# A change to a kernel

A Trainium2 kernel in raw Bass. Each change is traced through the code before it is run; then its result is given, and at the end why.

## The inputs

From the reference program:

~~~python
kernel_name = 'mk_gnn_resnorm_d4_gnn_r8_4a4dd9'
~~~

The reference program's inputs, by name, type and shape:

~~~text
x: float32 [6250, 128]
src: int32 [106250]
dst: int32 [106250]
edge_attr_64: float32 [106250, 64]
node_vec: float32 [6250]
L0_gnn_Wrel1: float32 [512, 128]
L0_gnn_brel1: float32 [512]
L0_gnn_Wroot1: float32 [512, 128]
L0_gnn_g1: float32 [512]
L0_gnn_b1: float32 [512]
L0_gnn_Wrel2: float32 [512, 512]
L0_gnn_brel2: float32 [512]
L0_gnn_Wroot2: float32 [512, 512]
L0_gnn_g2: float32 [512]
L0_gnn_b2: float32 [512]
L0_gnn_Wcls: float32 [128, 512]
L0_gnn_bcls: float32 [128]
L1_gnn_W1: float32 [128, 128]
L1_gnn_b1: float32 [128]
L1_gnn_W2: float32 [128, 128]
L3_gnn_Wl: float32 [128, 128]
L3_gnn_bl: float32 [128]
L3_gnn_Wr: float32 [128, 128]
L3_gnn_br: float32 [128]
L3_gnn_We: float32 [64, 128]
L3_gnn_att: float32 [4, 32]
L3_gnn_bias_out: float32 [128]
L3_gnn_gn_weight: float32 [128]
L3_gnn_gn_bias: float32 [128]
L3_gnn_gn_mean_scale: float32 [128]
~~~

## The kernel

This version passes the check below. Parts that the changes do not touch are left out, as marked.

~~~python
import concourse.bass as bass
from concourse import mybir
from contextlib import ExitStack
F32 = mybir.dt.float32
BF16 = mybir.dt.bfloat16
I32 = mybir.dt.int32
ALU = mybir.AluOpType
ACT = mybir.ActivationFunctionType
AX = mybir.AxisListType
N = 6250
E = 106250
F = 128
DH = 512
DE = 64
HEADS = 4
C = F // HEADS
FN = F + 1
FH = F + HEADS
P = 128
NT = -(-N // P)
NTP = NT + NT % 2
# ... lines 22 to 25 left out
U = 16
# ... lines 27 to 36 left out
BLK = TURNS3
HJ = HEADS * BLK
LEN = U3 * P
FX = F + 2 * HEADS + DE
# ... lines 41 to 45 left out
EPS = 1e-5
W = 2 * F + 1
def wait(eng, sem, value):
    if isinstance(value, int) and value <= 0:
        return
    eng.wait_ge(sem, value)
def turns(eng, body, n, last=0):
    body(0)
    with eng.Fori(1, n) as it:
        body(it)
class Memory:
    def __init__(self, nc, ctx):
        self.nc, self.ctx, self.sems = nc, ctx, []
# ... lines 59 to 63 left out
    def sb(self, name, shape, dt=F32):
        return self.ctx.enter_context(self.nc.sbuf_tensor(name, shape, dt))
    def bank(self, name):
        return self.ctx.enter_context(self.nc.psum_tensor(name, [P, 512], F32))
    def sem(self, name):
        self.sems.append(self.nc.alloc_semaphore(name))
        return self.sems[-1]
# ... lines 71 to 74 left out
def prepare(nc, g, a):
    with ExitStack() as ctx:
# ... lines 77 to 102 left out
        s_x = m.sem("s_x")
# ... lines 104 to 119 left out
        with nc.Block() as block:
            @block.gpsimd
            def _(p):
# ... lines 123 to 138 left out
                p.affine_select(out=g.ident[:, :], in_=g.ident[:, :], compare_op=ALU.not_equal, fill=1.0,
                                base=0, pattern=[[-1, P]], channel_multiplier=1).then_inc(s_init, 1)
# ... lines 141 to 216 left out
                def link(ins):
                    step(ins)
                    v.wait_ge(s_v, done)
# ... lines 220 to 263 left out
def max_pass(nc, g, tag, table, acc, clear=False):
    with ExitStack() as ctx:
# ... lines 266 to 285 left out
        s_go = m.sem(f"s_go{tag}")
# ... lines 287 to 304 left out
        with nc.Block() as block:
# ... lines 306 to 324 left out
                def body(it):
                    for h in range(2):
                        if not isinstance(it, int):
                            s.wait_ge(s_run, it * NG - NG + 2 * h + 2)
                        rows = g.d0flat[bass.ds(it * (U * P) + h * (U * P // 2), U * P // 2)]
                        s.dma_start(reset[:, h, :], rows.partition_broadcast(P)).then_inc(s_rst[h], 16)
                    if clear:
                        s.dma_start(g.M[bass.ds(it * P, P), 0:NT * P], zero[:, :]).then_inc(s_clear, 16)
# ... lines 333 to 384 left out
                def body(it):
                    for q in range(NG):
                        G = it * NG + q
                        for lag, stage in ((3, select), (1, transposed), (2, back)):
                            if not (isinstance(it, int) and q < lag):
                                stage(G - lag, (q - lag) % NG)
# ... lines 391 to 399 left out
            def _(v):
# ... lines 401 to 421 left out
                def add(G, q, k, T):
                    if k == 0:
                        wait(v, s_sel, G + 1)
                    wait(v, s_acc, G * GS + k)
                    to = acc[:, bass.ds(T[k] * P, P)]
                    v.tensor_tensor(to, to, sel[q % 2][:, k * P:(k + 1) * P], ALU.add).then_inc(s_acc, 1)
# ... lines 428 to 444 left out
                def step(it, q, last=0):
# ... lines 446 to 448 left out
                    at = lambda lag: (G - lag, (q - lag) % NG)
# ... lines 450 to 453 left out
                    if new:
# ... lines 455 to 457 left out
                        T = tiles_of(G, tregs)
# ... lines 459 to 470 left out
                    if new:
# ... lines 472 to 475 left out
                        v.tensor_tensor(nd[:, :], posd[:, :], poss, ALU.subtract).then_inc(s_c, 1)
# ... lines 477 to 488 left out
                    if new:
                        v.wait_ge(s_c, G * NCH + 3)
                        v.reciprocal(wn[:, :], dz[:, :]).then_inc(s_c, 1)
# ... lines 492 to 494 left out
                    if new:
                        v.wait_ge(s_c, G * NCH + 4)
                        v.scalar_tensor_tensor(out=w2[:, q % 2, :], in0=nd[:, :], scalar=0.0, in1=wn[:, :],
                                               op0=ALU.is_equal, op1=ALU.subtract).then_inc(s_c, 1)
                def body(it):
                    for q in range(NG):
                        step(it, q)
# ... lines 502 to 506 left out
        self.sem, self.names = sem, names
    def value(self, it, name, j):
        return it * (2 * len(self.names)) + 2 * self.names.index(name) + j + 1
    def wait(self, eng, it, name, j):
        eng.wait_ge(self.sem, self.value(it, name, j))
class Chain:
    def __init__(self, eng, sem, it, per):
        self.eng, self.sem, self.base, self.per, self.n = eng, sem, it * per, per, 0
    def link(self, ins):
        self.n += 1
        ins.then_inc(self.sem, 1)
        self.eng.wait_ge(self.sem, self.base + self.n)
    def end(self):
        assert self.n == self.per, (self.n, self.per)
def nodes_layernorm(v, ch, x, tmp, mean, var, s_root):
    ch.link(v.tensor_reduce(mean, x, AX.X, ALU.add))
    ch.link(v.tensor_scalar(mean, mean, 1.0 / F, None, ALU.mult))
    ch.link(v.tensor_tensor(x, x, bc_last(mean, F), ALU.subtract))
    ch.link(v.tensor_tensor(tmp, x, x, ALU.mult))
    ch.link(v.tensor_reduce(var, tmp, AX.X, ALU.add))
    ch.link(v.tensor_scalar(var, var, 1.0 / F, EPS, ALU.mult, ALU.add))
    ready = ch.n
    v.wait_ge(s_root, 1)
    ch.link(v.reciprocal(var, var))
    ch.link(v.tensor_tensor(x, x, bc_last(var, F), ALU.mult))
    return ready
def root_of_variance(block, ready, s, var, s_root):
    @block.scalar
    def _(e):
        e.wait_ge(s, ready)
        e.activation(var[:, :], var[:, :], ACT.Sqrt).then_inc(s_root, 1)
HALF_TILES = NTP // 2
HT = -(-ET // NTP)
def layer0(nc, g, a, tag, first, second):
    both = first and second
    with ExitStack() as ctx:
        m = Memory(nc, ctx)
        KD = DH // P
        sb = lambda name, shape: m.sb(name + tag, shape)
# ... lines 546 to 549 left out
        w12 = sb("w12", [P, 2, F])
        vec = {n: sb(n, [P, DH]) for n in ("brel1", "g1", "b1", "brel2", "g2", "b2")}
        vec.update({n: sb(n, [P, F]) for n in ("bcls", "L1b1")})
        xs, xT = sb("xs", [P, 2, F]), sb("xT", [P, 2, P])
        low, finite = sb("low", [P, 2, P]), sb("finite", [P, 2, P])
        agg = sb("agg", [P, 2, P])
        h = [sb(f"h{i}", [P, 2, DH]) for i in range(2)]
        hT = [sb(f"hT{i}", [P, 2, DH]) for i in range(2)]
# ... lines 558 to 564 stand in the diff
        big = [m.bank(f"big{tag}{j}") for j in range(2)]
        small = [m.bank(f"small{tag}{j}") for j in range(2)]
        s_w = m.sem("s_w" + tag)
        s_load = [m.sem(f"s_load{tag}{j}") for j in range(2)]
        s_store = [m.sem(f"s_store{tag}{j}") for j in range(2)]
        s_chain = m.sem("s_chain" + tag)
        if both:
            keyb = g.posb[:, 0:2 * (HT + 2) * P].rearrange("p (i w) -> p i w", i=2)
# ... lines 573 to 580 left out
        s_go = m.sem("s_go" + tag)
        pe_names, act_names, dve_names = [], [], []
        if first:
            pe_names += ["xT", "h1", "h1T"]
            act_names += ["xs", "xT", "root1", "h1T"] + ([] if both else ["hr"])
            dve_names += ["agg", "var1", "h1"]
        if second:
            pe_names += ["h2", "h2T", "cls", "yT", "x12"]
            act_names += ["root2", "h2T", "rooty", "yT", "x2"]
            dve_names += ([] if both else ["agg2"]) + ["var2", "h2", "vary", "y", "x12"]
        pe = Events(m.sem("s_pe" + tag), pe_names)
        act = Events(m.sem("s_act" + tag), act_names)
        dve = Events(m.sem("s_dve" + tag), dve_names)
        LINKS = 2 * ((2 + 6) * first + 2 * (second and not both) + (6 + 6 + 1) * second)
# ... lines 595 to 601 left out
        with nc.Block() as block:
            if both:
                @block.gpsimd
                def _(p):
                    def body(it):
                        for i in range(2):
                            p.wait_ge(s_cv, (it * 2 + i + 1) * 4)
                            p.sem_inc(s_go, 1)
                            for k in range(HT):
                                p.indirect_dma_start(out=g.M.rearrange("d s -> (d s)").unsqueeze(1),
                                                     out_offset=bass.IndirectOffsetOnAxis(ap=place[:, i, k:k + 1], axis=0),
                                                     in_=cnt[:, i, k:k + 1], in_offset=None).then_inc(s_put[i], 16)
                    turns(p, body, HALF_TILES)
            @block.sync
            def _(s):
                for to, of in loads:
                    s.dma_start(to, of).then_inc(s_w, 16)
                def body(it):
                    if both:
                        for i in range(2):
                            if not isinstance(it, int):
# ... lines 623 to 625 left out
                    for j in range(2):
                        T = it * 2 + j
                        if first and not both:
                            act.wait(s, it, "h1T", j)
                            s.dma_start(g.hT[bass.ds(T * P, P), :], hT[0][:, j, :]).then_inc(s_store[j], 16)
                            act.wait(s, it, "hr", j)
                            for q in range(KD):
                                s.dma_start(g.hq[q][bass.ds(T * P, P), 0:F], hr[:, j, q * F:(q + 1) * F]
                                            ).then_inc(s_store[j], 16)
                        if second:
                            if not both:
                                if not isinstance(it, int):
                                    pe.wait(s, it - 1, "h2", j)
                                s.dma_start(hT[0][:, j, :], g.hT[bass.ds(T * P, P), :]).then_inc(s_load[j], 16)
# ... lines 640 to 646 stand in the diff
                turns(s, body, HALF_TILES)
                if both:
# ... lines 649 to 656 stand in the diff
                    for j in range(2):
                        dve.wait(s, it, name, j)
                        s.activation(root[:, i, j:j + 1], mv[:, i, j, 1:2], ACT.Sqrt).then_inc(act.sem, 1)
                def body(it):
                    J = range(2)
                    if first:
                        for j in J:
                            s.activation(xs[:, j, :], g.xflat[:, bass.ds((it * 2 + j) * F, F)], ACT.Copy
                                         ).then_inc(act.sem, 1)
                        for j in J:
                            pe.wait(s, it, "xT", j)
                            s.activation(xT[:, j, :], tr[j][:, 0:P], ACT.Copy).then_inc(act.sem, 1)
                        roots(it, "var1", 0)
                        for j in J:
                            pe.wait(s, it, "h1T", j)
                            if not both and not isinstance(it, int):
                                s.wait_ge(s_store[j], it * (16 * (1 + KD)))
                            s.activation(hT[0][:, j, :], tr[j][:, :], ACT.Relu).then_inc(act.sem, 1)
                        if not both:
# ... lines 676 to 678 left out
                    if second:
                        roots(it, "var2", 1)
                        for j in J:
                            pe.wait(s, it, "h2T", j)
                            s.activation(hT[1][:, j, :], tr[j][:, :], ACT.Relu).then_inc(act.sem, 1)
                        roots(it, "vary", 2)
                        for j in J:
                            pe.wait(s, it, "yT", j)
# ... lines 687 to 695 stand in the diff
                t.wait_ge(s_w, 16 * len(loads))
                def body(it):
                    J = range(2)
                    later = not isinstance(it, int)
                    if first:
                        for j in J:
                            act.wait(t, it, "xs", j)
                            if later and not both:
# ... lines 704 to 716 left out
                    if second:
                        for j in J:
                            if both:
# ... lines 720 to 723 left out
                            for k in range(KD):
                                ins = t.matmul(big[j][:, :], hT[0][:, j, k * P:(k + 1) * P], wroot2[:, k, :],
                                               start=k == 0, stop=both and k == KD - 1)
                            if not both:
# ... lines 728 to 736 left out
                        for j in J:
                            act.wait(t, it, "h2T", j)
                            if later:
                                act.wait(t, it - 1, "x2", j)
# ... lines 741 to 753 left out
            def _(v):
                v.wait_ge(s_w, 16 * len(loads))
                def body(it):
# ... lines 757 to 759 left out
                    def count(n):
                        if not both:
                            return
                        for c in range(counted[0], counted[0] + n):
# ... lines 764 to 773 left out
                            if k == HT - 1:
# ... lines 775 to 777 left out
                                at = bass.ds((it * 2 + i) * HT, HT)
# ... lines 779 to 781 left out
                                v.tensor_tensor(move[:, :], move[:, :], g.other[:, at], ALU.bitwise_and).then_inc(s_cv, 1)
                                v.wait_ge(s_cv, (it * 2 + i) * 4 + 3)
                                v.tensor_tensor(place[:, i, :], g.place[:, at], move[:, :], ALU.bitwise_xor).then_inc(s_cv, 1)
                        counted[0] += n
                    def stats(j, i, x):
                        ch.link(v.bn_stats(st[:, i, j, :], x))
                        v.sem_inc(s_go, 1)
                        ch.link(v.bn_aggr(mv[:, i, j, :], st[:, i, j, :]))
                        v.tensor_scalar(mv[:, i, j, 1:2], mv[:, i, j, 1:2], EPS, None, ALU.add).then_inc(dve.sem, 1)
                    def norm(j, i, x, root_of):
                        act.wait(v, it, root_of, j)
                        ch.link(v.reciprocal(mv[:, i, j, 1:2], root[:, i, j:j + 1]))
                        ch.link(v.tensor_scalar(x, x, mv[:, i, j, 0:1], mv[:, i, j, 1:2], ALU.subtract, ALU.mult))
# ... lines 795 to 806 left out
                    if first:
                        for j in J:
                            part = g.accT[:, bass.ds((it * 2 + j) * P, P)]
# ... lines 810 to 812 left out
                            v.tensor_tensor(agg[:, j, :], finite[:, j, :], part, ALU.mult).then_inc(dve.sem, 1)
                        affine(0, "h1", ("brel1", "g1", "b1"), "root1")
                    if second:
# ... lines 816 to 837 left out
                        for j in J:
                            pe.wait(v, it, "x12", j)
                            to = g.yflat[:, bass.ds((it * 2 + j) * F, F)]
# ... lines 841 to 852 left out
            def _(v):
                v.memset(half[:, :, :], 0.5).then_inc(s_half, 1)
            @block.sync
            def _(s):
                s.wait_ge(s_half, 1)
                for q in range(DH // F):
                    s.dma_start(g.hq[q][:, F:2 * F].rearrange("(t p) f -> p t f", p=P), half[:, :, :]).then_inc(s_out, 16)
                    s.dma_start(g.hq[q][0:N, 2 * F:2 * F + 1], a["node_vec"].unsqueeze(1)).then_inc(s_out, 16)
                s.wait_ge(s_out, 32 * (DH // F))
# ... lines 862 to 866 left out
            def _(s):
                s.dma_start(g.agg2[q, :, :], g.accT).then_inc(s_k, 16)
                s.wait_ge(s_k, 16)
def all_have_equal(nc, g):
    CH = 512
# ... lines 872 to 897 left out
            def _(t):
                for c, (lo, n) in enumerate(chunks):
                    t.wait_ge(s_v, max(1, c))
                    t.matmul(shown[c % 2][:, 0:n], g.ones[:, :], high[:, lo:lo + n], start=True, stop=True
                             ).then_inc(s_t, 1)
def sum_pass(nc, g, tag, table, acc):
    with ExitStack() as ctx:
# ... lines 905 to 909 left out
        s_idx, s_go = m.sem(f"s_idx{tag}"), m.sem(f"s_go{tag}")
# ... lines 911 to 914 left out
        with nc.Block() as block:
# ... lines 916 to 947 left out
            def _(v):
# ... lines 949 to 955 left out
                def add(G, q):
                    v.load(regs, g.T[0:1, bass.ds(G * GS, GS)])
                    T = [v.snap(r, min_val=0, max_val=NT - 1) for r in regs]
                    wait(v, s_sel, G + 1)
                    for k in range(GS):
                        wait(v, s_acc, G * GS + k)
                        to = acc[:, bass.ds(T[k] * FN, FN)]
# ... lines 963 to 978 left out
def finish1(nc, g, tag):
    with ExitStack() as ctx:
        m = Memory(nc, ctx)
        mean, var = m.sb("mean1" + tag, [P, NTP]), m.sb("var1" + tag, [P, NTP])
        acc = g.acc[:, :].rearrange("p (t f) -> p t f", f=FN)
        s, s_root = m.sem("s_fin1" + tag), m.sem("s_root1" + tag)
# ... lines 985 to 987 left out
            def _(v):
                ch = Chain(v, s, 0, 0)
                ch.link(v.tensor_copy(g.deg[:, :], acc[:, :, F]))
                ch.link(v.tensor_tensor(g.y[:, :, :], g.y[:, :, :], bc_last(g.deg[:, :], F), ALU.mult))
                ch.link(v.tensor_tensor(g.xflat, g.xflat, g.yflat, ALU.add))
                ch.link(v.tensor_tensor(g.x[:, :, :], g.x[:, :, :], acc[:, :, 0:F], ALU.add))
                ready.append(nodes_layernorm(v, ch, g.x[:, :, :], g.y[:, :, :], mean[:, :], var[:, :], s_root))
            root_of_variance(block, ready[0], s, var, s_root)
CHAINS = 8
def scatter_pass(nc, g):
    HP = U * P // 2
    with ExitStack() as ctx:
# ... lines 1000 to 1008 left out
        before = m.sb("before2", [P, GS])
# ... lines 1010 to 1027 left out
        s_add = [m.sem(f"s_add2{i}") for i in range(CHAINS)]
        s_go = m.sem("s_go2")
        LK = 4
        with nc.Block() as block:
            @block.gpsimd
            def _(p):
# ... lines 1034 to 1036 left out
                p.affine_select(out=lower[:, :], in_=lower[:, :], compare_op=ALU.is_gt, fill=0.0,
                                base=0, pattern=[[-1, P]], channel_multiplier=1).then_inc(s_ini, 1)
# ... lines 1039 to 1058 left out
            def _(s):
# ... lines 1060 to 1062 left out
                def body(it):
                    for h in range(2):
                        if not isinstance(it, int):
                            s.wait_ge(s_same, it * NG - NG + 2 * h + 2)
                        at = bass.ds(it * (U * P) + h * HP, HP)
                        s.dma_start(dstb[:, h, :], g.drelflat[at].partition_broadcast(P)).then_inc(s_b[h], 16)
                        s.dma_start(srcb[:, h, :], g.srcflat[at].partition_broadcast(P)).then_inc(s_b[h], 16)
# ... lines 1070 to 1076 left out
                def body(it):
                    for q in range(NG):
                        G = it * NG + q
                        wait(s, s_v, G + 1)
                        wait(s, s_s, G - 1)
                        s.activation(val[:, q % 2, :], vps[q % 2][:, :], ACT.Copy).then_inc(s_vc, 1)
                        if not (isinstance(it, int) and q < 1):
                            sums(G - 1, (q - 1) % NG)
# ... lines 1085 to 1087 left out
            def _(t):
# ... lines 1089 to 1097 left out
                def body(it):
                    for q in range(NG):
                        G = it * NG + q
                        t.load(regs, g.T[0:1, bass.ds(G * GS, GS)])
                        T = [t.snap(r, min_val=0, max_val=NT - 1) for r in regs]
# ... lines 1103 to 1113 left out
            def _(v):
# ... lines 1115 to 1117 left out
                def body(it):
                    for q in range(NG):
# ... lines 1120 to 1141 left out
                        v.tensor_scalar(far[:, :], srcs, spare[:, :], -1.0, ALU.subtract, ALU.mult).then_inc(s_c, 1)
# ... lines 1143 to 1150 left out
def add_sums(nc, g):
    with ExitStack() as ctx:
        m = Memory(nc, ctx)
        part = [m.sb(f"part{i}", [P, NTP, F]) for i in range(2)]
        s, s_ld = m.sem("s_fin2g"), [m.sem(f"s_ld2{i}") for i in range(2)]
        with nc.Block() as block:
            @block.sync
            def _(y):
                for c in range(CHAINS):
                    wait(y, s, c - 1)
                    y.dma_start(part[c % 2][:, :, :], g.sums[c][0:NP, :].rearrange("(t p) f -> p t f", p=P)
                                ).then_inc(s_ld[c % 2], 16)
            @block.vector
            def _(v):
                ch = Chain(v, s, 0, 0)
                for c in range(CHAINS):
                    v.wait_ge(s_ld[c % 2], 16 * (c // 2 + 1))
                    ch.link(v.tensor_tensor(g.x[:, :, :], g.x[:, :, :], part[c % 2][:, :, :], ALU.add))
def dense_tables(nc, g, a):
    with ExitStack() as ctx:
# ... lines 1171 to 1182 left out
        first, after = m.sb("first_t", [P, KB]), m.sb("after_t", [P, KB])
# ... lines 1184 to 1188 left out
        s_ini, s_ld = m.sem("s_init_t"), m.sem("s_ldt")
# ... lines 1190 to 1192 left out
        with nc.Block() as block:
            @block.gpsimd
            def _(p):
# ... lines 1196 to 1200 left out
                p.iota(spare[:, :], [[P, KB * P]], base=0, channel_multiplier=1).then_inc(s_ini, 1)
                p.memset(g.earlier[:, :], EARLIER).then_inc(s_ini, 1)
                p.wait_ge(s_ini, 7)
                p.affine_select(out=g.earlier[:, :], in_=g.earlier[:, :], compare_op=ALU.is_gt, fill=1.0,
                                base=P, pattern=[[-1, 3 * P]], channel_multiplier=1).then_inc(s_ini, 1)
            @block.sync
            def _(s):
                s.wait_ge(s_ini, 4)
                for to, name in ((dst_i, "dst"), (src_i, "src")):
                    s.dma_start(to[:, 0:ET // P, :], a[name][0:full * P].rearrange("(b p e) -> p b e", p=P, e=P)).then_inc(s_ld, 16)
                    s.dma_start(to[0:EF - full, ET // P, :],
                                a[name][full * P:EF * P].rearrange("(p e) -> p e", e=P)).then_inc(s_ld, 16)
                    s.dma_start(to[EF - full:EF - full + 1, ET // P, 0:EREM], a[name][EF * P:E].unsqueeze(0)).then_inc(s_ld, 16)
                s.dma_start(next_i[:, 0:ET // P], a["dst"][P:(full + 1) * P].rearrange("(b p e) -> p b e", p=P, e=P)[:, :, 0]
                            ).then_inc(s_ld, 16)
                s.dma_start(next_i[0:EF - full - 1, ET // P:ET // P + 1],
                            a["dst"][(full + 1) * P:EF * P].rearrange("(p e) -> p e", e=P)[:, 0:1]).then_inc(s_ld, 16)
                s.dma_start(next_i[EF - full - 1:EF - full, ET // P:ET // P + 1],
                            a["dst"][EF * P:EF * P + 1].unsqueeze(0)).then_inc(s_ld, 16)
# ... lines 1220 to 1225 left out
            def _(t):
                t.wait_ge(s_v, 16)
                i = 0
                for b in range(KB):
                    for of in (key, src_f, dst_f):
                        wait(t, s_cp, i - 1)
                        t.transpose(tr[i % 2][:, 0:P], of[:, b, :], g.ident[:, :]).then_inc(s_tr, 1)
                        i += 1
                t.matmul(badp[:, 0:1], g.ones[:, :], bad[:, :], start=True, stop=True).then_inc(s_bad, 1)
            @block.vector
            def _(v):
                ch = Chain(v, s_v, 0, 0)
                v.wait_ge(s_ld, 16 * 9)
# ... lines 1239 to 1247 left out
                ch.link(v.tensor_scalar(pad[:, :, :], dst_f[:, :, :], float(N), None, ALU.is_ge))
                ch.link(v.scalar_tensor_tensor(out=key[:, :, :], in0=pad[:, :, :], scalar=float(1 << 23), in1=key[:, :, :],
                                               op0=ALU.mult, op1=ALU.add))
                ch.link(v.tensor_scalar(first[:, :], dst_f[:, :, 0], float(N), None, ALU.min))
                ch.link(v.tensor_tensor(whole[:, :], first[:, :], dst_f[:, :, P - 1], ALU.is_equal))
                ch.link(v.tensor_scalar(after[:, :], next_i[:, :], float(N), None, ALU.min))
                ch.link(v.tensor_tensor(wide[:, :], after[:, :], first[:, :], ALU.subtract))
# ... lines 1255 to 1258 left out
                assert ch.n == 16
                i = 0
                for b in range(KB):
                    for to in (g.keycol[:, b * P:(b + 1) * P], cols_i[:, 0, b * P:(b + 1) * P], cols_i[:, 1, b * P:(b + 1) * P]):
                        v.wait_ge(s_tr, i + 1)
                        v.tensor_copy(to, tr[i % 2][:, 0:P]).then_inc(s_cp, 1)
                        i += 1
                v.wait_ge(s_cp, i)
                ch.link(v.tensor_scalar(mask[:, :], cols_i[:, 1, :], NT * P, -1, ALU.is_ge, ALU.mult))
                ch.link(v.tensor_scalar(cols_i[:, 1, :], cols_i[:, 1, :], 13, None, ALU.arith_shift_left))
                ch.link(v.tensor_tensor(g.place[:, :], cols_i[:, 0, :], cols_i[:, 1, :], ALU.bitwise_or))
                ch.link(v.tensor_scalar(spare_row[:, :], spare_row[:, :], 13, None, ALU.arith_shift_left))
                ch.link(v.tensor_tensor(spare[:, :], spare[:, :], spare_row[:, :], ALU.bitwise_or))
                ch.link(v.tensor_tensor(g.other[:, :], g.place[:, :], spare[:, :], ALU.bitwise_xor))
                ch.link(v.tensor_tensor(mask[:, :], mask[:, :], g.other[:, :], ALU.bitwise_and))
                ch.link(v.tensor_tensor(g.place[:, :], g.place[:, :], mask[:, :], ALU.bitwise_xor))
# ... lines 1275 to 1280 stand in the diff
    PAIRS = CH // 2
    assert NT == WC * CH + 1 and CH == 2 * PAIRS
    with ExitStack() as ctx:
        m = Memory(nc, ctx)
        x3 = m.sb("x3d", [P, NT, 3, F], BF16)
        part = 7
        rest = m.sb("restd", [P, 2, part, F])
        mat = m.sb("matd", [P, 2, NT, WC * P], BF16)
        ps = [m.bank(f"psd{i}") for i in range(4)]
        s_x, s_ld, s_pe, s_add = m.sem("s_xd"), [m.sem(f"s_ldd{i}") for i in range(2)], m.sem("s_ped"), m.sem("s_addd")
        tmp = m.sb("tmpd", [P, 4, F])
        with nc.Block() as block:
            @block.sync
            def _(s):
                def load(c, b, w):
                    s.dma_start(mat[:, b, :, 0:w * P],
                                g.M[0:NT * P, bass.ds(c * (WC * P), w * P)].rearrange("(t p) s -> p t s", p=P)
                                ).then_inc(s_ld[b], 16)
                def body(it):
                    for b in range(2):
                        wait(s, s_pe, (it * 2 + b - 1) * WC)
                        load(it * 2 + b, b, WC)
                load(0, 0, WC)
                load(1, 1, WC)
                with s.Fori(1, PAIRS) as it:
                    for b in range(2):
                        s.wait_ge(s_pe, (it * 2 + b - 1) * WC)
                        load(it * 2 + b, b, WC)
                s.wait_ge(s_pe, (CH - 1) * WC)
                load(CH, 0, 1)
            @block.tensor
            def _(t):
                t.wait_ge(s_x, 4 * NT // part)
                def tile(S, b, k):
                    wait(t, s_add, S - 3)
                    for T in range(NT):
                        ins = t.matmul(ps[k][:, 0:3 * F], mat[:, b, T, k * P:(k + 1) * P],
                                       x3[:, T, :, :].rearrange("p i f -> p (i f)"), start=T == 0, stop=T == NT - 1)
                    ins.then_inc(s_pe, 1)
                def body(it):
                    for b in range(2):
                        t.wait_ge(s_ld[b], 16 * (it + 1))
                        for k in range(WC):
                            tile((it * 2 + b) * WC + k, b, k)
                turns(t, body, PAIRS)
                t.wait_ge(s_ld[0], 16 * (PAIRS + 1))
                tile(CH * WC, 0, 0)
            @block.vector
            def _(v):
                n = 0
                def link(ins):
                    nonlocal n
                    ins.then_inc(s_x, 1)
                    n += 1
                for c in range(NT // part):
                    at = slice(c * part, (c + 1) * part)
                    r = rest[:, c % 2, :, :]
                    link(v.tensor_copy(x3[:, at, 0, :], g.x[:, at, :]))
                    v.wait_ge(s_x, n)
                    link(v.tensor_tensor(r, g.x[:, at, :], x3[:, at, 0, :], ALU.subtract))
                    v.wait_ge(s_x, n)
                    link(v.tensor_copy(x3[:, at, 1, :], r))
                    v.wait_ge(s_x, n)
                    link(v.tensor_tensor(x3[:, at, 2, :], r, x3[:, at, 1, :], ALU.subtract))
                v.wait_ge(s_x, n)
                assert n == 4 * NT // part
                def add(S, k):
                    to = g.xflat[:, bass.ds(S * F, F)]
                    v.wait_ge(s_pe, S + 1)
                    v.tensor_tensor(tmp[:, k, :], to, ps[k][:, 0:F], ALU.add).then_inc(s_x, 1)
                    v.wait_ge(s_x, S * 2 + 4 * NT // part + 1)
                    v.tensor_tensor(tmp[:, k, :], tmp[:, k, :], ps[k][:, F:2 * F], ALU.add).then_inc(s_x, 1)
                    v.wait_ge(s_x, S * 2 + 4 * NT // part + 2)
                    v.tensor_tensor(to, tmp[:, k, :], ps[k][:, 2 * F:3 * F], ALU.add).then_inc(s_add, 1)
                def body(it):
                    for i in range(2 * WC):
                        add(it * (2 * WC) + i, i % WC)
                turns(v, body, PAIRS)
                add(CH * WC, 0)
def finish2(nc, g):
    with ExitStack() as ctx:
        m = Memory(nc, ctx)
        mean, var = m.sb("mean2", [P, NTP]), m.sb("var2", [P, NTP])
        tmp = m.sb("tmp2", [P, NTP, F])
        ready, s_root, s_fin = [], m.sem("s_root2"), m.sem("s_fin2")
        with nc.Block() as block:
            @block.vector
            def _(v):
                ch = Chain(v, s_fin, 0, 0)
                ready.append(nodes_layernorm(v, ch, g.x[:, :, :], tmp[:, :, :], mean[:, :], var[:, :], s_root))
            root_of_variance(block, ready[0], s_fin, var, s_root)
def layer3_nodes(nc, g, a):
    with ExitStack() as ctx:
# ... lines 1374 to 1378 left out
        xr, rest = m.sb("xr3w", [P, 2, F]), m.sb("rest3", [P, 2, F])
# ... lines 1380 to 1382 left out
        s_store = [m.sem(f"s_store3{j}") for j in range(2)]
        pe = Events(m.sem("s_pe3"), ["xT", "lr"])
        act = Events(m.sem("s_act3"), ["xs", "xT"])
        dve = Events(m.sem("s_dve3"), ["xl", "xr", "hi", "rest", "mid", "lo"])
        with nc.Block() as block:
            @block.sync
            def _(s):
# ... lines 1390 to 1392 left out
                def body(it):
                    for j in range(2):
                        dve.wait(s, it, "xl", j)
                        s.dma_start(g.xl_rows[bass.ds((it * 2 + j) * P, P), :], xl[:, j, :]).then_inc(s_store[j], 16)
                    for j in range(2):
                        dve.wait(s, it, "xr", j)
                        s.dma_start(g.xr_rows[bass.ds((it * 2 + j) * P, P), :], xr[:, j, :]).then_inc(s_store[j], 16)
                turns(s, body, HALF_TILES)
                for j in range(2):
                    s.wait_ge(s_store[j], 32 * HALF_TILES)
            @block.scalar
            def _(s):
                def body(it):
                    for j in range(2):
                        if not isinstance(it, int):
                            pe.wait(s, it - 1, "xT", j)
                        s.activation(xs[:, j, :], g.xflat[:, bass.ds((it * 2 + j) * F, F)], ACT.Copy).then_inc(act.sem, 1)
                    for j in range(2):
                        pe.wait(s, it, "xT", j)
                        s.activation(xT[:, j, :], tr[j][:, 0:P], ACT.Copy).then_inc(act.sem, 1)
                turns(s, body, HALF_TILES)
# ... lines 1414 to 1428 left out
            def _(v):
                v.wait_ge(s_w, 64)
                def part(it, j, i):
# ... lines 1432 to 1454 left out
def score_pass(nc, g, a):
    HP = 2 * GS * P
    with ExitStack() as ctx:
# ... lines 1458 to 1481 left out
        s_go = m.sem("s_go3")
# ... lines 1483 to 1485 left out
        with nc.Block() as block:
# ... lines 1487 to 1549 left out
            def _(t):
                regs = [t.alloc_register(f"v3{j}") for j in range(GS)]
                def body(it):
                    for q in range(NG3):
                        G, c, b = it * NG3 + q, q % NG, q % 2
                        t.load(regs, g.T[0:1, bass.ds(G * GS, GS)])
                        T = [t.snap(r, min_val=0, max_val=NT - 1) for r in regs]
# ... lines 1557 to 1568 left out
            def _(v):
# ... lines 1570 to 1574 left out
                def heads(it, q):
                    G = it * NG3 + q
                    wait(v, s_w, G + 1)
                    to = g.score[:, :].rearrange("p (c h j) -> p c h j", h=HEADS, j=BLK)[:, GS * q:GS * (q + 1), :, bass.ds(it, 1)]
# ... lines 1579 to 1606 left out
                def body(it):
                    for q in range(NG3):
                        step(it, q)
                turns(v, body, TURNS3)
                step(TURNS3, 0, False)
def segment_weights(nc, g):
    with ExitStack() as ctx:
# ... lines 1614 to 1616 left out
        S = m.sb("S6", [HJ, LEN])
# ... lines 1618 to 1627 left out
        small = m.bank("small6")
# ... lines 1629 to 1637 left out
        with nc.Block() as block:
            @block.vector
            def _(v):
# ... lines 1641 to 1680 left out
                for b in range(Q):
                    part = slice(b * 4 * P, (b + 1) * 4 * P)
# ... lines 1683 to 1691 left out
            def _(s):
                for h in range(HEADS):
                    s.dma_start(reset[h * BLK:(h + 1) * BLK, 0:LEN],
                                g.d0row[0:SPX, :].rearrange("(j c) e -> j (c e)", c=U3)).then_inc(s_rst, 16)
# ... lines 1696 to 1734 left out
def self_loops(nc, g, a):
    with ExitStack() as ctx:
# ... lines 1737 to 1745 left out
        s_c, s_x, s_e = m.sem("s_cl"), m.sem("s_xln"), m.sem("s_el")
        pe = Events(m.sem("s_pel"), ["lT", "z"])
        act = Events(m.sem("s_actl"), ["ls", "lT", "z"])
        LINKS = 13
        s_go = m.sem("s_gol")
        acc = g.out[:, :].rearrange("p (t f) -> p t f", f=FX)
        with nc.Block() as block:
            @block.sync
            def _(s):
                s.dma_start(xl[:, :, :], g.xl_rows.rearrange("(t p) f -> p t f", p=P)).then_inc(s_x, 16)
                s.dma_start(xr[:, :, :], g.xr_rows.rearrange("(t p) f -> p t f", p=P)).then_inc(s_x, 16)
# ... lines 1757 to 1786 left out
            def _(v):
                ch = Chain(v, s_c, 0, 0)
                deg = g.deg[:, :]
# ... lines 1790 to 1809 left out
def weighted_pass(nc, g, a):
    with ExitStack() as ctx:
# ... lines 1812 to 1827 left out
        with nc.Block() as block:
            @block.sync
            def _(s):
                def body(it):
                    for q in range(NG3):
                        G, c = it * NG3 + q, q % NG
                        wait(s, s_val, G - NG + 1)
                        s.dma_start(rows[:, c, :].rearrange("p (k f) -> p k f", k=GS),
                                    g.rows[bass.ds(G * GS, GS), :, :].rearrange("k e f -> e k f")).then_inc(s_r[c], 16)
                turns(s, body, TURNS3)
# ... lines 1838 to 1879 left out
            def _(v):
# ... lines 1881 to 1883 left out
                def add(G, q):
                    v.load(regs, g.T[0:1, bass.ds(G * GS, GS)])
                    T = [v.snap(r, min_val=0, max_val=NT - 1) for r in regs]
                    wait(v, s_o, G + 1)
                    for k in range(GS):
                        wait(v, s_out, G * GS + k)
                        to = g.out[:, bass.ds(T[k] * FX, FX)]
                        v.tensor_tensor(to, to, ops[q % 2][k // 2][:, (k % 2) * FX:(k % 2 + 1) * FX], ALU.add
                                        ).then_inc(s_out, 1)
                def body(it):
                    for q in range(NG3):
                        G, c = it * NG3 + q, q % NG
                        wait(v, s_o, G - NG + 1)
                        v.tensor_tensor(hot[:, c, :, :], bc_mid(g.iota_n[:, :], GS),
                                        bc_last(g.drel[:, bass.ds(G * GS, GS)], P), ALU.is_equal).then_inc(s_hot, 1)
                        if not (isinstance(it, int) and q < 2):
                            add(G - 2, (q - 2) % NG)
# ... lines 1901 to 1903 left out
def finish3(nc, g, a):
    with ExitStack() as ctx:
# ... lines 1906 to 1916 left out
        s, s_w, s_root, s_sum, s_groot = m.sem("s5"), m.sem("s_w5"), m.sem("s_root5"), m.sem("s_sum5"), m.sem("s_gr5")
        ready = []
        with nc.Block() as block:
            @block.sync
            def _(e):
                e.dma_start(xl[:, :, :], g.xl_rows.rearrange("(t p) f -> p t f", p=P)).then_inc(s_w, 16)
                for n in names:
                    e.dma_start(vec[n][:, :], a["L3_gnn_" + n].partition_broadcast(P)).then_inc(s_w, 16)
            @block.vector
            def _(v):
# ... lines 1927 to 1929 left out
                acc = g.out[:, :].rearrange("p (t f) -> p t f", f=FX)
# ... lines 1931 to 1965 left out
            def _(t):
                for i, (bank, rows) in enumerate(((mp, out[:, :]), (vp, sqf))):
                    t.wait_ge(s, ready[i])
                    for T in range(NT):
                        w = g.valid if T == NT - 1 else g.ones
                        ins = t.matmul(bank[:, 0:F], w[:, :], rows[:, T * F:(T + 1) * F], start=T == 0, stop=T == NT - 1)
                    ins.then_inc(s_sum, 1)
            @block.scalar
            def _(e):
                e.wait_ge(s, ready[2])
                e.activation(scale[:, :], scale[:, :], ACT.Sqrt).then_inc(s_groot, 1)
                e.wait_ge(s, ready[3])
                e.activation(var[:, :], var[:, :], ACT.Sqrt).then_inc(s_root, 1)
# ... lines 1979 to 1986 left out
            def _(s):
                s.dma_start(g.We[:, :], a["L3_gnn_We"][:, :]).then_inc(s_w, 16)
                s.dma_start(g.att[:, :], a["L3_gnn_att"].rearrange("h c -> (h c)").partition_broadcast(P)).then_inc(s_w, 16)
                s.wait_ge(s_w, 32)
# ... lines 1991 to 2007 left out
def build(nc, a, out):
# ... lines 2009 to 2021 left out
    g.x2 = dram("x2", (NP, F))
    g.sums = [dram(f"sums{c}", (NP + P, F)) for c in range(CHAINS)]
    g.M = dram("edge_counts", (TURNS * P, PITCH), BF16)
# ... lines 2025 to 2028 left out
    with ExitStack() as ctx:
        ctx.enter_context(nc.allow_non_contiguous_dma(reason="columns of positions and node tiles, a few thousand words"))
# ... lines 2031 to 2034 left out
        g.T = m.sb("T", [1, SPX], I32)
# ... lines 2036 to 2042 left out
        g.deg = m.sb("deg", [P, NTP])
        g.x = m.sb("x_nodes", [P, NTP, F])
        g.xflat = g.x[:, :, :].rearrange("p t f -> p (t f)")
        with ExitStack() as c12:
            m12 = Memory(nc, c12)
            g.acc = m12.sb("acc", [P, NTP * FN])
            g.accT = g.acc[:, 0:NP]
            g.y = m12.sb("y_nodes", [P, NTP, F])
            g.yflat = g.y[:, :, :].rearrange("p t f -> p (t f)")
            with ExitStack() as c0:
                m0 = Memory(nc, c0)
# ... lines 2054 to 2057 left out
                with ExitStack() as cp:
                    g.posb = Memory(nc, cp).sb("posb", [P, NP])
                    prepare(nc, g, a)
                    dense_tables(nc, g, a)
                    max_pass(nc, g, "a", g.xp[0:N, :], g.accT, True)
                    all_have_equal(nc, g)
                    lack = nc.values_load(g.lack[0:1, 0:1], min_val=0, max_val=N + 2 * KB * P)
                    with nc.If(lack > 0):
# ... lines 2066 to 2068 left out
                        for q in range(DH // F):
                            max_pass(nc, g, f"q{q}", g.hq[q][0:N, :], g.accT)
                            keep_agg2(nc, g, q)
                        layer0(nc, g, a, "s", False, True)
                        sum_pass(nc, g, "1g", g.x2[0:N, :], g.acc[:, :])
                        finish1(nc, g, "g")
                        scatter_pass(nc, g)
                        add_sums(nc, g)
# ... lines 2077 to 2084 stand in the diff
        store(nc, g, out)
def store(nc, g, out):
    with ExitStack() as ctx:
        s_o = Memory(nc, ctx).sem("s_stored")
        with nc.Block() as block:
            @block.sync
            def _(s):
                s.dma_start(out[0:(NT - 1) * P, :].rearrange("(t p) f -> p t f", p=P), g.x[:, 0:NT - 1, :]).then_inc(s_o, 16)
                s.dma_start(out[(NT - 1) * P:N, :], g.x[0:N - (NT - 1) * P, NT - 1, :]).then_inc(s_o, 16)
                s.wait_ge(s_o, 32)
def kernel(**inputs):
# ... lines 2096 to 2102 left out
    for name, v in inputs.items():
        v = np.asarray(v)
        if name in transposed:
            v, name = v.T, transposed[name]
# ... lines 2107 to 2117 left out
    out = nc.dram_tensor("out", (N, F), F32, kind="ExternalOutput").ap()
# ... lines 2119 to 2121 left out
~~~

## The check

Each version is built for the chip and then run in the instruction-level simulator with its race detector on. The run must end, and the outputs must be finite and agree with the reference within bounds. A version can fail by a data race, a semaphore race, a deadlock, NaN or inf, wrong values, a read of memory that it has not written, or a refusal by the build. The simulator fills memory that was never written with NaN and refuses most reads of bytes that still belong to an earlier tile.

## Change 1, to the kernel above

~~~diff
--- before.py
+++ after.py
@@ -558,7 +558,7 @@
         hr = sb("hr", [P, 2, DH])
         agg2, low2 = sb("agg2", [P, 2, DH]), sb("low2", [P, 2, DH])
         y, yT = sb("y", [P, 2, F]), sb("yT", [P, 2, P])
-        x2 = sb("x2", [P, 2, F])
+        x2 = None if both else sb("x2", [P, 2, F])
         st, mv = sb("st", [P, 3, 2, 6]), sb("mv", [P, 3, 2, 2])
         root = sb("root", [P, 3, 2])
         tr = [m.bank(f"tr{tag}{j}") for j in range(2)]
@@ -640,7 +640,7 @@
                                 s.dma_start(agg2[:, j, :].rearrange("p (q n) -> p q n", q=KD),
                                             g.agg2[:, :, bass.ds(T * P, P)].rearrange("q p n -> p q n")
                                             ).then_inc(s_load[j], 16)
-                    if second:
+                    if second and not both:
                         for j in range(2):
                             act.wait(s, it, "x2", j)
                             s.dma_start(g.x2[bass.ds((it * 2 + j) * P, P), :], x2[:, j, :]).then_inc(s_store[j], 16)
@@ -649,8 +649,9 @@
                     for i in range(2):
                         s.wait_ge(s_put[i], 16 * HT * HALF_TILES)
                 per = 16 * HALF_TILES * (1 if second else 1 + KD)
-                for j in range(2):
-                    s.wait_ge(s_store[j], per)
+                if not both:
+                    for j in range(2):
+                        s.wait_ge(s_store[j], per)
             @block.scalar
             def _(s):
                 def roots(it, name, i):
@@ -687,9 +688,13 @@
                             s.activation(yT[:, j, :], tr[j][:, 0:P], ACT.Copy).then_inc(act.sem, 1)
                         for j in J:
                             dve.wait(s, it, "x12", j)
-                            if not isinstance(it, int):
-                                s.wait_ge(s_store[j], it * 16)
-                            s.activation(x2[:, j, :], small[j][:, F:2 * F], ACT.Copy).then_inc(act.sem, 1)
+                            if both:
+                                to = g.accT[:, bass.ds((it * 2 + j) * P, P)]
+                            else:
+                                to = x2[:, j, :]
+                                if not isinstance(it, int):
+                                    s.wait_ge(s_store[j], it * 16)
+                            s.activation(to, small[j][:, F:2 * F], ACT.Copy).then_inc(act.sem, 1)
                 turns(s, body, HALF_TILES)
             @block.tensor
             def _(t):
@@ -1275,6 +1280,122 @@
                 ch.link(v.tensor_tensor(g.other[:, :], g.place[:, :], spare[:, :], ALU.bitwise_xor))
                 v.wait_ge(s_bad, 1)
                 v.tensor_copy(g.bad[:, :], badp[:, 0:1])
+def dense_sum(nc, g):
+    WC = 2
+    CH = NT // WC
+    PAIRS = CH // 2
+    assert NT == WC * CH + 1 and CH == 2 * PAIRS
+    BANKS = 2 * WC
+    with ExitStack() as ctx:
+        m = Memory(nc, ctx)
+        x2 = g.acc[:, 0:NT * F].rearrange("p (t f) -> p t f", f=F)
+        x3 = m.sb("x3s", [P, NT, 3 * F + 2], BF16)
+        part = 7
+        rest = m.sb("rests", [P, 2, part, F])
+        mat = m.sb("mats", [P, 2, NT, WC * P], BF16)
+        tmp, z = m.sb("tmp_ds", [P, BANKS, F]), m.sb("z_ds", [P, BANKS, F])
+        st, mv = m.sb("st_ds", [P, BANKS, 6]), m.sb("mv_ds", [P, BANKS, 2])
+        root = m.sb("root_ds", [P, BANKS])
+        ps = [m.bank(f"pss{i}") for i in range(BANKS)]
+        s_ld = [m.sem(f"s_lds{i}") for i in range(2)]
+        s_x, s_pe, s_add = m.sem("s_x_ds"), m.sem("s_pe_ds"), m.sem("s_add_ds")
+        s_var, s_root, s_chain = m.sem("s_var_ds"), m.sem("s_root_ds"), m.sem("s_chain_ds")
+        s_go = m.sem("s_go_ds")
+        SPLIT = 4 * NT // part + 1
+        with nc.Block() as block:
+            @block.sync
+            def _(s):
+                for c in range(CH + 1):
+                    w = min(WC, NT - c * WC)
+                    wait(s, s_pe, (c - 1) * WC)
+                    s.dma_start(mat[:, c % 2, :, 0:w * P], g.M[c * WC * P:(c * WC + w) * P, 0:NT * P], transpose=True
+                                ).then_inc(s_ld[c % 2], 16)
+            @block.tensor
+            def _(t):
+                t.wait_ge(s_x, SPLIT)
+                def tile(S, b, k):
+                    wait(t, s_add, S - BANKS + 1)
+                    for T in range(NT):
+                        ins = t.matmul(ps[b * WC + k][:, 0:3 * F + 1], mat[:, b, T, k * P:(k + 1) * P],
+                                       x3[:, T, 0:3 * F + 1], start=T == 0, stop=T == NT - 1)
+                    ins.then_inc(s_pe, 1)
+                def body(it):
+                    for b in range(2):
+                        t.wait_ge(s_ld[b], 16 * (it + 1))
+                        for k in range(WC):
+                            tile((it * 2 + b) * WC + k, b, k)
+                turns(t, body, PAIRS)
+                t.wait_ge(s_ld[0], 16 * (PAIRS + 1))
+                tile(CH * WC, 0, 0)
+            @block.scalar
+            def _(e):
+                def one(S, i):
+                    e.wait_ge(s_var, S + 1)
+                    e.activation(root[:, i:i + 1], mv[:, i, 1:2], ACT.Sqrt).then_inc(s_root, 1)
+                def body(it):
+                    for i in range(BANKS):
+                        one(it * BANKS + i, i)
+                turns(e, body, PAIRS)
+                one(PAIRS * BANKS, 0)
+            @block.vector
+            def _(v):
+                n = 0
+                def link(ins):
+                    nonlocal n
+                    ins.then_inc(s_x, 1)
+                    n += 1
+                link(v.memset(x3[:, :, 3 * F:3 * F + 1], 1.0))
+                for c in range(NT // part):
+                    at = slice(c * part, (c + 1) * part)
+                    r = rest[:, c % 2, :, :]
+                    hi, mid, lo = (x3[:, at, i * F:(i + 1) * F] for i in range(3))
+                    link(v.tensor_copy(hi, x2[:, at, :]))
+                    v.wait_ge(s_x, n)
+                    link(v.tensor_tensor(r, x2[:, at, :], hi, ALU.subtract))
+                    v.wait_ge(s_x, n)
+                    link(v.tensor_copy(mid, r))
+                    v.wait_ge(s_x, n)
+                    link(v.tensor_tensor(lo, r, mid, ALU.subtract))
+                v.wait_ge(s_x, n)
+                assert n == SPLIT
+                LINKS = 8
+                def add(ch, S, i):
+                    to, of = g.xflat[:, bass.ds(S * F, F)], g.yflat[:, bass.ds(S * F, F)]
+                    v.wait_ge(s_pe, S + 1)
+                    v.tensor_copy(g.deg[:, bass.ds(S, 1)], ps[i][:, 3 * F:3 * F + 1]).then_inc(s_chain, 1)
+                    ch.n += 1
+                    ch.link(v.tensor_tensor(tmp[:, i, :], to, ps[i][:, 0:F], ALU.add))
+                    ch.link(v.tensor_tensor(tmp[:, i, :], tmp[:, i, :], ps[i][:, F:2 * F], ALU.add))
+                    v.tensor_tensor(tmp[:, i, :], tmp[:, i, :], ps[i][:, 2 * F:3 * F], ALU.add).then_inc(s_add, 1)
+                    v.wait_ge(s_add, S + 1)
+                    ch.link(v.scalar_tensor_tensor(out=z[:, i, :], in0=of, scalar=g.deg[:, bass.ds(S, 1)], in1=tmp[:, i, :],
+                                                   op0=ALU.mult, op1=ALU.add))
+                    ch.link(v.bn_stats(st[:, i, :], z[:, i, :]))
+                    v.sem_inc(s_go, 1)
+                    ch.link(v.bn_aggr(mv[:, i, :], st[:, i, :]))
+                    v.tensor_scalar(mv[:, i, 1:2], mv[:, i, 1:2], EPS, None, ALU.add).then_inc(s_var, 1)
+                def norm(ch, S, i):
+                    to = g.xflat[:, bass.ds(S * F, F)]
+                    v.wait_ge(s_root, S + 1)
+                    ch.link(v.reciprocal(mv[:, i, 1:2], root[:, i:i + 1]))
+                    ch.link(v.tensor_scalar(to, z[:, i, :], mv[:, i, 0:1], mv[:, i, 1:2], ALU.subtract, ALU.mult))
+                def body(it):
+                    ch = Chain(v, s_chain, it, BANKS * LINKS)
+                    if isinstance(it, int):
+                        ch.base, ch.n = -2, 2
+                    else:
+                        ch.base = it * (BANKS * LINKS) - 2
+                    for i in range(BANKS):
+                        S = it * BANKS + i
+                        if i or not isinstance(it, int):
+                            norm(ch, S - 1, (i - 1) % BANKS)
+                        add(ch, S, i)
+                turns(v, body, PAIRS)
+                ch = Chain(v, s_chain, 0, 0)
+                ch.base = PAIRS * BANKS * LINKS - 2
+                norm(ch, CH * WC - 1, BANKS - 1)
+                add(ch, CH * WC, 0)
+                norm(ch, CH * WC, 0)
 def dense_pass(nc, g):
     WC = 4
     CH = NT // WC
@@ -2077,8 +2198,9 @@
                     with nc.Else():
                         nc.all_engine_barrier()
                         layer0(nc, g, a, "b", True, True)
-                        sum_pass(nc, g, "1", g.x2[0:N, :], g.acc[:, :])
-                        finish1(nc, g, "")
+                        cp.close()
+                        c0.close()
+                        dense_sum(nc, g)
         dense_pass(nc, g)
         finish2(nc, g)
         layer3(nc, g, a)
~~~

### Trace

1. Hunks in order.
- `x2` in `layer0` becomes None when `both`.
- The sync store of `x2` is limited to `second and not both`.
- The closing `s_store` waits are limited to `not both`.
- ACT "x2" now writes `g.accT` at tile `it*2+j` when `both`.
- New `dense_sum`: SBUF `x3s`, `rests`, `mats`, `tmp_ds`, `z_ds`, `st_ds`, `mv_ds`, `root_ds`; four banks `pss0..3`; semaphores `s_lds`, `s_x_ds`, `s_pe_ds`, `s_add_ds`, `s_var_ds`, `s_root_ds`, `s_chain_ds`, `s_go_ds`.
- `build` closes `cp` and `c0`, and calls `dense_sum` instead of `sum_pass` and `finish1`.

2. Does the new ACT write to `g.accT` hit a tile still being read? DVE reads `part = g.accT[...(it*2+j)*P...]` for "agg". ACT writes the same tile only after `dve.wait(s, it, "x12", j)`. Event "x12" of trip `it` comes after "agg" of that trip on one in-order semaphore. At it=0, 1 and 24 the tiles are 0/1, 2/3 and 48/49; the next trip reads other tiles. Closed by that wait.

3. Does removing the stores strand a wait? Under `both` the sync engine no longer increments `s_store` for x2. The ACT wait `s_store[j], it*16` is now in the else branch, the h1T wait is guarded by `not both`, and the final waits by `if not both`. No stranded wait is printed. The `s_put` waits, which land the writes to `g.M`, remain.

4. Shapes: NT = 49, WC = 2, CH = 24, PAIRS = 12, so the assert 49 = 48+1 holds. `x2` covers 6272 words of `g.acc`'s 6450. A matmul writes 385 fp32 columns, 1540 bytes, inside one 2 KiB bank. Its K and M are 128, its inputs are bf16 and its output is fp32.

5. DMA loop: c runs 0..24, with w = 2 until c = 24, where w = 1. Chunk 2 waits `s_pe >= 2`, which is tiles 0 and 1 done, so slot 0 is free. Chunk 24 waits 46, so chunk 22 is done. `s_ld[0]` receives 13 increments of 16 and `s_ld[1]` receives 12. PE waits 16*(it+1) and finally 16*13 = 208. Two loads in flight use different semaphores. Closed.

6. The transpose: all are issued from sync, one stream, so the two-stream corruption in the Trainium skill's "DMA: Bandwidth & Descriptors" does not arise. The dtype is bf16, the destination is SBUF, and 256 or 128 rows are multiples of 16. The needed result is `mat[p,T,d] = M[d, T*128+p]`; the three-dimensional destination has the size 128x49x256 for it. The Trainium skill does not say how the builder orders T, so a small doubt stays.

7. PSUM: tile S uses bank S % 4 and waits `s_add >= S-3`, which means tile S-4 was evacuated. The deg copy and the first two adds are awaited through `s_chain` before the third add raises `s_add`. At S = 48 bank 0 waits 45. No bank conflict.

8. Chain counts: at it=0, base = -2 and n = 2. The deg copy makes the semaphore 1 and n 3; the first link makes them 2 and 4, and waits 2. An add counts six (copy, two adds, scalar op, stats, aggr) and a norm two. Trip 0 has four adds and three norms: 30. Trip 1 has base 32-2 = 30. The total after 12 trips is 30+11*32 = 382, equal to 12*32-2. The tail agrees.

9. ACT handshake: the EPS add raises `s_var` to S+1, ACT writes `root`, and `s_root` S+1 gates the reciprocal. The reciprocal overwrites `mv` only after ACT has read it. Slot i is used again at S+4, after norm S. Closed.

10. Initial split: one memset and seven groups of four links give 29 = SPLIT; 4*49//7+1 = 29. PE waits 29. Column 384 is 1.0, so the product there is the row sum of M, the in-degree. Column 385 is never written but the operand stops at 385 columns, exclusive.

11. Arithmetic: `finish1` formed y*deg + x + acc and normalised over F. Here z = y*deg + x + sum, then the bn statistics, EPS, Sqrt and reciprocal. The same values result for tiles 0..48.

12. Space: x3s 37828, rests 7168, mats 50176, tmp and z 4096, small 144 give 99412 bytes; with acc 25800 and y 25600 the sum is 150812. `dense_pass`, without acc and y, needs 37632+7168+100352+2048 = 147200 on the same base. That is 3612 bytes more than `dense_pass` needs; the base's total is left out, so no refusal is shown. Closing `cp` and `c0` early drops posb and the tables, which `dense_sum` does not read.

13. What did the replaced `finish1` write that `dense_sum` does not? It had `tensor_copy(g.deg[:, :], acc[:, :, F])`, 50 columns, and normalised 50 tiles of `g.x`. The new code writes `g.deg[:, bass.ds(S, 1)]` for S = 0..48 only. Tile 49 of `g.x` keeps its earlier contents, which `layer0` already reads through `g.xflat` over 50 tiles, so it is written. Column 49 of `g.deg` has no printed writer on this path: `finish1(nc, g, "g")` lies in the other branch, which does not run here.

14. Is column 49 read? `g.deg` is `[P, NTP]` in the outer scope and lives on. `self_loops` opens its vector stream with `deg = g.deg[:, :]`, all 50 columns. The instructions using it are left out, so whether they read the whole view or slices is not shown, nor whether `prepare` clears deg. Before the change no clearing was needed, because `finish1` wrote every column. On the printed lines the whole-view operand takes in 128 unwritten words, which the simulator holds as NaN.

15. Weighing: every semaphore, bank and slot in `dense_sum` closes. Riskier remainders are the transpose layout and space, neither shown wrong. The one fault the printed lines point to is the read of column 49 of `g.deg` in `self_loops`, certain on every schedule if the whole view is used. The forecast is a read of never-written memory, which could be met as NaN.

Verdict before the run: it reads memory that it has not written, or goes out of bounds (chance of passing: 36 in 100).

### Result

The version read memory that it had not written, or went out of bounds.

~~~text
RuntimeError: Attempt to read data for sbuf tensor deg (id: 17) accessed memory that's partially uninitialized
~~~

## Trying a fix

Steps 13 and 14 found this fault. The message's `deg` is `g.deg`, `[P, NTP]` with 50 columns; `dense_sum` writes columns 0 to 48, so "partially uninitialized" fits column 49. The read is likely in `self_loops`. A memset of `NT:NTP` supplies what `finish1` did.

~~~diff
--- before.py
+++ after.py
@@ -1302,5 +1302,5 @@
         s_var, s_root, s_chain = m.sem("s_var_ds"), m.sem("s_root_ds"), m.sem("s_chain_ds")
         s_go = m.sem("s_go_ds")
-        SPLIT = 4 * NT // part + 1
+        SPLIT = 4 * NT // part + 2
         with nc.Block() as block:
             @block.sync
@@ -1346,4 +1346,5 @@
                     n += 1
                 link(v.memset(x3[:, :, 3 * F:3 * F + 1], 1.0))
+                link(v.memset(g.deg[:, NT:NTP], 0.0))
                 for c in range(NT // part):
                     at = slice(c * part, (c + 1) * part)
~~~

Two memsets and 28 split links make 30, which equals the new `SPLIT`, so the assert and the TensorE wait agree. Column 49 becomes 0.0 and lands before any later block. No space is added. The remaining risk is a wrong value or another unwritten read in the left-out lines of `self_loops` or after it, or in the handling of tile 49, that this message hid; the patch itself is likely sufficient. Chance of passing: 85 in 100.

The patched version passed the check.

The run confirms that defining column 49 and counting that link in `SPLIT` removes the refused read; the patched version was not run on a chip. The patch cures the fault and gives up no part of the change. The run does not name the reader: `self_loops` was inferred from the printed view, and its uses are left out. If `self_loops` is the first reader, a memset of that column there, waited for before the view is used and with the counts adjusted if it is a link, would also do. Whether the memset changes any value that `store` writes is not shown, since the lines that use `deg` are left out.

## Why change 1 failed

The deciding rule, that unwritten memory may as a rule not be read, is the check's. Before the change, the whole-view copy in `finish1` met it, padding included.

On a chip (not run) the word would hold leftover bytes. It belongs to a padding tile, and `store` writes out tiles 0 to 48 only; whether it reaches a valid row through the left-out lines is not shown, so harm is unclear.

The trace in hindsight. The forecast was right. Step 13 decided it, by comparing the 50 columns that `finish1` wrote with the 49 that `dense_sum` writes; step 14 found the likely reader. Step 14 rested on left-out lines of `self_loops` and on a possible clearing of `deg` in `prepare`; the message settles that part of `deg` was unwritten when read. The doubts on the transpose layout in step 6 and on space in step 12 are settled by the patched version, which keeps both, for the build and simulator only.

To carry over. When a whole-tensor write is replaced by a per-tile loop, compare the columns written with the declared width, padding included, and look for later readers that take the whole view.
